# A change to a kernel

A Trainium2 kernel in raw Bass. Each change is traced through the code before it is run; then its result is given, and at the end why.

## The inputs

From the reference program:

~~~python
kernel_name = 'mk_audio_tower_d1_tok_audfeat1024_r4_93ba7c'
~~~

The reference program's inputs, by name, type and shape:

~~~text
x: float32 [32, 375, 256]
L0_tok_conv_w: float32 [256, 256, 2]
L0_tok_conv_b: float32 [256]
L0_tok_ln_gamma: float32 [256]
L0_tok_ln_beta: float32 [256]
L0_attn_W_q: float32 [256, 256]
L0_attn_W_k: float32 [256, 256]
L0_attn_W_v: float32 [256, 256]
L0_attn_W_o: float32 [256, 256]
L0_attn_W_down_kv: float32 [256, 64]
L0_attn_W_up_k: float32 [64, 256]
L0_attn_W_up_v: float32 [64, 256]
L0_ffn_gate_w: float32 [16, 256]
L0_ffn_Wg: float32 [16, 1024, 256]
L0_ffn_Wu: float32 [16, 1024, 256]
L0_ffn_Wd: float32 [16, 256, 1024]
L0_ffn_Sg: float32 [512, 256]
L0_ffn_Su: float32 [512, 256]
L0_ffn_Sd: float32 [256, 512]
~~~

## The kernel

This version passes the check below. Parts that the changes do not touch are left out, as marked.

~~~python
import numpy as np
import concourse.bass as bass
from concourse import mybir
from contextlib import ExitStack
F32, F16, I32 = mybir.dt.float32, mybir.dt.float16, mybir.dt.int32
ALU = mybir.AluOpType
ACT = mybir.ActivationFunctionType
AX = mybir.AxisListType
B, S, D = 32, 188, 256
HT = S // 2
TILES = 2 * B
T = B * S
NH, HD = 16, 16
E, CAP = 16, 2 * T // 16
FF, SF = 4 * D, 2 * D
DL = 64
ROW = D + E
WSCALE = 64.0
# ... lines 19 to 21 left out
CG = 4
CH = T // 8
NJ = CH // HT
SLOT_A, SLOT_B = 24, 32
SLOT_TILES = 6
# ... lines 27 to 37 left out
QE = 4
QC = QE * 64
HP = NH // 2
NS = 12
LEAD = 18
KR = 3 * HD
CW = 3 * 128
HS = CW // 2
TAIL = S - 128
MW = HP + 64
C_ID, C_ONES, C_LOW, C_DECAY = 0, 128, 256, 384
# ... lines 49 to 59 left out
class Chain:
    def __init__(self, eng, sem):
        self.eng, self.sem, self.base, self.n = eng, sem, 0, 0
# ... lines 63 to 68 left out
    def wait(self):
        self.eng.wait_ge(self.sem, self.base + self.n)
    def enter(self, i, per):
        self.start, self.per, self.n = self.base + self.n, per, 0
# ... lines 73 to 76 left out
def build(nc, x_t, conv_w, conv_b, gamma, beta, wq, wk_t, wv_t, wo, w_down, w_up_k, w_up_v, gate, s_g, s_u, s_d,
# ... lines 78 to 80 left out
    q_dram, k_dram = (nc.dram_tensor(f"{n}_halves", (B, 2, 2, 128, S), F16) for n in ("q", "k"))
    o_dram = nc.dram_tensor("weighed", (4, 128, S), F32)
    r_dram = nc.dram_tensor("inverse_sums", (NH, S), F32)
    ctx = ExitStack()
    with ctx:
# ... lines 86 to 90 left out
        bank = [PSUM[:, 512 * i:512 * (i + 1)] for i in range(8)]
        C = sb("constants", [128, C_ALL])
        ident = C[:, C_ID:C_ID + 128]
        H = sb("hidden", [128, TILES, D])
# ... lines 95 to 125 left out
        at2 = Place()
        QD, KD = ([at2(HP * CW, F16) for _ in range(2)] for _ in range(2))
        assert at2.at <= W_ALL
        at2.at = W_ALL
# ... lines 130 to 132 left out
        XTH, XTL = ([at2(2 * S, F16) for _ in range(2)] for _ in range(2))
        XF, QF, KF, VF = at2(2 * S), at2(2 * S), at2(2 * S), at2(2 * D)
        QS, KS2 = at2(4 * S, F16), at2(4 * S, F16)
        QX, KX = ([at2(HP * S, F16) for _ in range(2)] for _ in range(2))
        MAX = [at2(2 * HP + MW) for _ in range(2)]
        SC = [at2(S) for _ in range(4)]
        PT = at2(NS * S)
        OS = [at2(4 * S) for _ in range(2)]
        OD, RD, ON = at2(2 * S), at2(2 * S), at2(2 * S)
        SUMS, RS = at2(47), at2(47)
        OTH, OTL = at2(2 * S, F16), at2(2 * S, F16)
        AGGR2 = at2(4)
# ... lines 145 to 151 stand in the diff
        XR = [at3(2 * D) for _ in range(RING)]
        SCT = [Place(prep + (2 + j) * 2 * D)(CHUNK) for j in range(2)]
        PSC = at3(TILES * E)
        LT = [at3(CHUNK), Place(prep + 2 * D)(CHUNK)]
        LMAX, LSUM, LINV = ([at3(E) for _ in range(2)] for _ in range(3))
        SD2 = at3(TILES)
        XR += [Place(at3.at + i * 2 * D)(2 * D) for i in range(2)]
        A16, B16 = (Place(at3.at + i * CH)(8 * 128, F16) for i in range(2))
# ... lines 160 to 174 left out
        IDX = sb("slot_tokens", [128, E, SLOT_TILES], I32)
# ... lines 176 to 180 left out
        XG = [Place(4136)(SLOT_TILES * ROW), at6(SLOT_TILES * ROW)]
# ... lines 182 to 185 left out
        at6.at = 4136 + SLOT_TILES * ROW
# ... lines 187 to 193 left out
        def meet(eng):
            eng.drain().then_inc(engines_met, 1)
            met[id(eng)] = met.get(id(eng), 0) + 5
            eng.wait_ge(engines_met, met[id(eng)])
# ... lines 198 to 209 left out
        s_done, scaled, st_done, multiplied, shifted, exp_done, weighed = (
            sem(n) for n in ("scores_done", "max_done", "turned_scores_done", "multiplied", "max_taken", "exp_done", "weighed"))
        mt_done, mth_ready, mt_ready = sem("max_turned"), sem("max_hi_ready"), sem("max_lo_ready")
        xn_ready, xt_done, xf_ready, xtl_ready = (sem(n) for n in ("xn_ready", "xt_done", "xf_ready", "xtl_ready"))
        xth_ready, qh_ready, kh_ready = sem("xth_ready"), sem("qh_ready"), sem("kh_ready")
        q_done, qf_ready, ql_ready, k_done, kf_ready, kl_ready = (
            sem(n) for n in ("q_done", "qf_ready", "ql_ready", "k_done", "kf_ready", "kl_ready"))
        v_done, vf_ready, v_ready = sem("v_done"), sem("vf_ready"), sem("v_ready")
        os_ready, sums_inverse, on_ready, oth_ready, otl_ready, y_done, y_added, dve2 = (
            sem(n) for n in ("os_ready", "sums_inverse", "on_ready", "oth_ready", "otl_ready", "y_done", "y_added", "dve2"))
        q_out, k_out, o_out, od_in, sums_in, rs_out, rd_in = (
            sem(n) for n in ("q_out", "k_out", "o_out", "od_in", "sums_in", "rs_out", "rd_in"))
        s_in, st_in = [sem("s_in0"), sem("s_in1")], [sem("st_in0"), sem("st_in1")]
# ... lines 223 to 229 stand in the diff
            if not isinstance(count, int) or count > 0:
                eng.wait_ge(sem_, count)
        def ahead(b, par, j, lag):
            return b + (j + lag) // NS, (par + (j + lag) // NS) % 2, (j + lag) % NS
        def tiles_of(i):
            return [(u, (2 * i + u) // 3, (2 * i + u) % 3) for u in range(2)]
# ... lines 236 to 247 stand in the diff
            body(1, 1, 1)
            with eng.Fori(1, B // 4 - 1) as i:
                body(2 * i, 0, 2)
                body(2 * i + 1, 1, 2)
            body(B // 2 - 2, 0, 3)
            body(B // 2 - 1, 1, 3)
# ... lines 254 to 297 left out
        def rows_ready(eng, b):
            pooled = on_pool(b)
            eng.wait_ge(row_ready[pooled], sum(on_pool(a) == pooled for a in range(b + 1)))
        def normal_rows(eng, tensor_scalar, b):
            if b >= XRING:
                eng.wait_ge(rt_done, b - XRING + 1)
                eng.wait_ge(row_out[b % XRING], 32 * (b // XRING))
# ... lines 305 to 311 left out
        def turned_batches(s, late):
            first = 4 * s + 2 + 2 * late
            return range(first, min(first + 2, B))
        def in_two(eng, dst, src, landed):
            for rows in (slice(0, 80), slice(80, HT)):
                eng.dma_start(dst[rows], src[rows]).then_inc(landed, 16)
        def row_slots_out(eng, slots_):
            for i in slots_:
                eng.wait_ge(row_out[i], 32 * len(range(i, B, XRING)))
        passed = sem("waits_passed")
        def hold(eng):
            eng.sem_inc(passed, 1)
        @block.sync
        def _(sp):
            sp.dma_start(C[:, :], const).then_inc(const_in, 16)
            for dst, src in ((WKT, wk_t), (WVT, wv_t), (WDN, w_down)):
                sp.dma_start(dst.rearrange("p (c n) -> p c n", c=2), src.rearrange("(c p) n -> p c n", p=128)).then_inc(fold_in, 16)
            sp.dma_start(WUK[0:DL, :], w_up_k).then_inc(fold_in, 16)
            sp.dma_start(WUV[0:DL, :], w_up_v).then_inc(fold_in, 16)
            sp.dma_start(WS[:, W_CONV:W_Q].rearrange("p (c n) -> p c n", c=4), conv_w.rearrange("(c p) n -> p c n", p=128)).then_inc(conv_w_in, 16)
            for dst, src in ((BIAS, conv_b), (GAM, gamma), (BET, beta)):
                sp.dma_start(dst, src.rearrange("(a n) -> a n", a=1).broadcast_to((128, D))).then_inc(bias_in, 16)
            for j in range(RING):
                sp.dma_start(XS[j], x_t[j, :, :]).then_inc(x_in[j], 16)
            for o, src, c in ((W_Q, wq, 2), (W_O, wo, 2)):
                sp.dma_start(WS[:, o:o + 512].rearrange("p (c n) -> p c n", c=c), src.rearrange("(c p) n -> p c n", p=128)).then_inc(weights_in, 16)
            sp.dma_start(WS[:, W_GATE:W_SG].rearrange("p (c n) -> p c n", c=2), gate.rearrange("(c p) n -> p c n", p=128)).then_inc(weights_in, 16)
            for o, src, c in ((W_SG, s_g, 2), (W_SU, s_u, 2), (W_SD, s_d, 4)):
                sp.dma_start(WS[:, o:o + 1024].rearrange("p (c n) -> p c n", c=c), src.rearrange("(c p) n -> p c n", p=128)).then_inc(weights_in, 16)
# ... lines 341 to 349 left out
            for par in range(2):
                sp.dma_start(MT[par], blank[:, 0:HS]).then_inc(blanks_in, 16)
            for i in range(4, B // RING):
                load_x(i)
                for par in range(2):
                    v = (*QD, *KD, *V)[2 * (i - 4) + par] if i < 7 else None
# ... lines 356 to 372 stand in the diff
                    hold(sp)
                    sp.dma_start(dram[c, :, :, :, :].rearrange("l c p n -> p (l c) n"), halves.rearrange("p (m n) -> p m n", m=4)).then_inc(landed, 16)
            def spread_halves(b, par):
                c = b + 2
                if valid(c):
                    if isinstance(c, int) and c < 2:
                        sp.wait_ge(blanks_in, 16 * 9)
                    sp.wait_ge(q_out, 16 * c + 16)
# ... lines 381 to 401 stand in the diff
                    hold(sp)
                    at_least(sp, on_ready, c)
                    hold(sp)
                    heads = r_dram[:, :].rearrange("(j g) n -> g j n", g=4)
                    for g in range(4):
                        sp.dma_start(RD[64 * (g % 2):64 * (g % 2) + 64, g // 2 * S:(g // 2 + 1) * S],
                                     heads[g].unsqueeze(1).broadcast_to((4, HD, S))).then_inc(rd_in, 16)
                write(k_dram, b + 3, KS2, kl_ready, k_out)
# ... lines 410 to 448 left out
            def load(e, i):
                src = (e_g, e_u, e_d)[i]
                sp.dma_start(WST[:, i * 2048:(i + 1) * 2048], src[e, :, :]).then_inc(w_in[i], 16)
# ... lines 452 to 464 left out
        def _(pool):
            nc.gpsimd.memset(BROW, 0.0).then_inc(rows_set, 1)
            nc.gpsimd.memset(ONE16, 1.0).then_inc(rows_set, 1)
            def add_beta(g, par):
                pool.wait_ge(scale_done, CG * g + CG)
                tiles_ = bass.ts(g, CG) if not isinstance(g, int) else slice(CG * g, CG * g + CG)
                nc.gpsimd.tensor_tensor(H[0:HT, tiles_, :], LN[par][0:HT, :].rearrange("p (t n) -> p t n", t=CG),
                                        BET[0:HT, :].unsqueeze(1).broadcast_to((HT, CG, D)), ALU.add).then_inc(bet_done, 1)
# ... lines 473 to 484 left out
            def low(dst, src, hi, src_ready, c, ready):
                if valid(c):
                    pool.wait_ge(src_ready, c + 1)
                    nc.gpsimd.tensor_tensor(dst, src, hi, ALU.subtract).then_inc(ready, 1)
            def heads_out(c, par):
# ... lines 490 to 495 stand in the diff
                if valid(c):
                    pool.wait_ge(o_out, 16 * c + 16)
                    at_least(pool, on_ready, c)
                    hold(pool)
                    heads = o_dram[:, :, :].rearrange("g (j r) n -> (g j) r n", r=32)
                    for i in range(2):
                        nc.gpsimd.dma_start(OD[:, i * S:(i + 1) * S], heads[8 * i:8 * i + 8, 0:HD, :]).then_inc(od_in, 16)
            def divide(c):
                if valid(c):
                    pool.wait_ge(od_in, 32 * c + 32)
                    pool.wait_ge(rd_in, 64 * c + 64)
                    at_least(pool, otl_ready, c)
                    nc.gpsimd.tensor_tensor(ON, OD, RD, ALU.mult).then_inc(on_ready, 1)
                    pool.wait_ge(on_ready, c + 1)
                    at_least(pool, y_done, c)
# ... lines 511 to 523 stand in the diff
                pool.wait_ge(ready_in, count)
                nc.gpsimd.tensor_tensor(dst, f, hi, ALU.subtract).then_inc(ready, 1)
            pool.wait_ge(rstd2_done, 1)
            for b in range(XRING):
                if on_pool(b):
                    normal_rows(pool, nc.gpsimd.tensor_scalar, b)
            for s in range(STEPS):
# ... lines 531 to 535 left out
                if s == FIRST:
                    pool.wait_ge(rt_done, B)
# ... lines 538 to 552 left out
            def gather(par, m):
                n = slot_rows(m)
                nc.gpsimd.indirect_dma_start(
                    XG[par][0:n, m * ROW:(m + 1) * ROW], None, xtab[:, :],
                    bass.IndirectOffsetOnAxis(ap=IDXG[par][0:n, m:m + 1], axis=0)).then_inc(xg_in[par], 16)
# ... lines 558 to 611 left out
        def _(act):
            def copy(dst, src, scale=1.0):
                return nc.scalar.activation(dst, src, ACT.Copy, scale=scale)
            act.wait_ge(m1_done, 1)
            copy(M1[0:DL, :], bank[0][0:DL, 0:256]).then_inc(m1_copied, 1)
            for i in range(2):
                act.wait_ge(fold_done, i + 1)
                copy(WS[:, W_K + 512 * i:W_K + 512 * (i + 1)], bank[2 + i][:, :]).then_inc(fold_copied, 1)
            act.wait_ge(half_added, 4)
            copy(WH[:, W_CONV:W_Q], WS[:, W_CONV:W_Q], WSCALE).then_inc(hi_done, 1)
# ... lines 622 to 624 left out
            copy(BHI[32:33, :], BIAS[32:33, :], WSCALE).then_inc(hi_done, 1)
            def high_input(b, j):
# ... lines 627 to 629 left out
                copy(XH[j], XS[j]).then_inc(xh_ready, 1)
            def conv_group(g, par, age):
# ... lines 632 to 640 left out
                if age == 0:
                    act.wait_ge(weights_in, 16 * 6)
                    copy(WH[:, W_Q:W_GATE], WS[:, W_Q:W_GATE], WSCALE).then_inc(hi_done, 1)
                if age == 1:
                    copy(WH[:, W_GATE:], WS[:, W_GATE:], WSCALE).then_inc(hi_done, 1)
# ... lines 646 to 652 left out
            def exponential(b, par, n):
                c, cpar, i = ahead(b, par, n, -1)
                if valid(c):
                    act.wait_ge(shifted, NS * c + i + 1)
                    at_least(act, weighed, 4 * c + i // 3 - 1)
                    nc.scalar.activation(PT[:, i % 6 * 2 * S:(i % 6 + 1) * 2 * S], TB[i % 3], ACT.Exp).then_inc(exp_done, 1)
            def evacuate(full, from_, c, done, ready):
                if valid(c):
                    act.wait_ge(done, c + 1)
                    copy(full, from_[:, 0:2 * S]).then_inc(ready, 1)
            def high(hi, full, c, in_place, ready, stored=None):
                if valid(c):
                    act.wait_ge(in_place, c + 1)
                    if stored is not None:
                        at_least(act, stored, 16 * c)
                    copy(hi, full).then_inc(ready, 1)
            def x_norm(c):
# ... lines 670 to 672 left out
                    act.wait_ge(xt_done, c)
                hold(act)
                for qt in range(2):
                    t = 2 * c + qt
# ... lines 677 to 704 stand in the diff
                    for h2 in range(2):
                        copy(MT[par][32 * h2:32 * h2 + HP, :], XB[0:HP, h2 * HS:(h2 + 1) * HS], -1.0 / 16).then_inc(mth_ready, 1)
            def keep_heads(c, cpar, g):
                if valid(c):
                    act.wait_ge(weighed, 4 * c + g + 1)
                    if g == 0:
                        at_least(act, o_out, 16 * c - 16)
                        at_least(act, sums_in, 16 * c - 16)
                    copy(OS[cpar][:, g * S:(g + 1) * S], OB).then_inc(os_ready, 1)
# ... lines 714 to 744 stand in the diff
            def values_of_slots(q, n):
                act.wait_ge(hot_a, q + 1)
                ao = AO[q % 2][0:HT, :].rearrange("p (a j w) -> p a j w", a=SLOT_A, j=NJ)
                for j in range(2 * n, 2 * n + 2):
                    last = copy(ao[:, :, j], ao[:, :, j], C[0:HT, C_VAL + j:C_VAL + j + 1])
                last.then_inc(hot_row, 1)
            def high_rows(b):
                act.wait_ge(rt_done, b + 1)
                k, at = tokens(b)
                copy(TOKH[:, k, :, at], turned_rows(b)).then_inc(rth_ready, 1)
            high_rows(0)
            high_rows(1)
            for s in range(STEPS):
# ... lines 758 to 763 left out
                nc.scalar.activation(SGEL[s % 2], bank[2 * (s % 2)][:, 0:CHUNK], ACT.Gelu, scale=1.0 / WSCALE).then_inc(gel_ready, 1)
                if s in exp_steps:
                    for q in exp_steps[s]:
                        act.wait_ge(lsub_done, q + 1)
                        v = PSC[0:HT, q * 16 * E:(q + 1) * 16 * E]
                        nc.scalar.activation(v, v, ACT.Exp, scale=1.0 / WSCALE).then_inc(lexp_done, 1)
# ... lines 770 to 772 left out
                copy(SHH[k % 2][:, m * CHUNK:(m + 1) * CHUNK], SHF[m]).then_inc(hh_ready, 1)
                for b in turned_batches(s, 1):
                    high_rows(b)
                for q in quads_at(s, 0):
# ... lines 777 to 781 left out
                    copy(LT[q // 3], bank[quad_bank[q]][:, 0:CHUNK]).then_inc(lt_ready, 1)
                if s in (LOGITS + 2, LOGITS + 3):
# ... lines 784 to 786 left out
                    copy(SCT[i], bank[6 + i][:, 0:4 * HT]).then_inc(sct_ready, 1)
# ... lines 788 to 792 left out
            def high_weights(e, i, h, par):
                act.wait_ge(w_in[i], 16 * e + 16)
                c = slice((4 * i + h) * 512, (4 * i + h + 1) * 512)
                copy(WEH[par][:, c], WST[:, c], WSCALE).then_inc(wh_ready[i], 1)
            def high_tokens(e):
                for i in range(4):
                    act.wait_ge(xgt_done, 4 * e + i + 1)
                    c, t0, n = i % 2, 512 * (i // 2), (512, CAP - 512)[i // 2]
                    copy(XGH[:, c * CAP + t0:c * CAP + t0 + n], bank[6 + c][:, 0:n]).then_inc(xgh_ready, 1)
            def expert(e, par, first, last):
                for s in range(17):
                    if s < 16:
                        act.wait_ge(egu_done, 16 * e + s + 1)
                        act.wait_ge(ehf_ready, 16 * e + s + 1)
                        nc.scalar.activation(EGEL[s % 2], bank[2 * (s % 2)][:, 0:CHUNK], ACT.Gelu, scale=1.0 / WSCALE).then_inc(egel_ready, 1)
                    if s > 0:
                        n, m = (s - 1) // 8, (s - 1) % 8
                        act.wait_ge(ehf_ready, 16 * e + s + 2)
                        copy(HEH[:, m * CAP + n * CHUNK:m * CAP + (n + 1) * CHUNK], EHF[(s - 1) % RING]).then_inc(ehh_ready, 1)
# ... lines 812 to 822 left out
        def _(dve):
# ... lines 824 to 832 left out
            def low_weights(c0, c1, count):
                dve.wait_ge(hi_done, count)
                nc.vector.scalar_tensor_tensor(WL[:, c0:c1], WS[:, c0:c1], WSCALE, WH[:, c0:c1], ALU.mult, ALU.subtract).then_inc(lo_done, 1)
            low_weights(W_CONV, W_Q, 1)
            dve.wait_ge(hi_done, 2)
            nc.vector.scalar_tensor_tensor(BROW[32:33, :], BIAS[32:33, :], WSCALE, BHI[32:33, :], ALU.mult, ALU.subtract).then_inc(lo_done, 1)
# ... lines 839 to 898 left out
            for par in range(2):
                nc.vector.memset(MAX[par][:, 3 * HP:2 * HP + MW], 0.0).then_inc(cleared, 1)
            def low_max(c, par):
                if valid(c):
                    dve.wait_ge(mth_ready, 2 * c + 2)
                    for h2 in range(2):
                        p = 32 * h2
                        last = nc.vector.scalar_tensor_tensor(
                            MT[par][64 + p:64 + p + HP, :], XB[0:HP, h2 * HS:(h2 + 1) * HS], -1.0 / 16,
                            MT[par][p:p + HP, :], ALU.mult, ALU.subtract)
                    last.then_inc(mt_ready, 1)
# ... lines 910 to 914 left out
            def add_out(c):
                if valid(c):
                    dve.wait_ge(y_done, c + 1)
                    hold(dve)
                    both = H[0:HT, bass.ts(c, 2), :].rearrange("p t n -> p (t n)")
                    nc.vector.scalar_tensor_tensor(both, WB[0:HT, :], 1.0 / WSCALE, both, ALU.mult, ALU.add).then_inc(y_added, 1)
            def row_stats(c, qt):
                if valid(c):
                    dve.wait_ge(y_added, c + 1)
                    hold(dve)
                    nc.vector.bn_stats(STAT2[qt][0:HT, :], H[0:HT, 2 * c + qt, :]).then_inc(dve2, 1)
            def row_moments(c):
                if valid(c):
                    dve.wait_ge(dve2, 5 * c + 2)
                    hold(dve)
                    for qt in range(2):
                        nc.vector.bn_aggr(AGGR2[0:HT, 2 * qt:2 * qt + 2], STAT2[qt][0:HT, :]).then_inc(dve2, 1)
            def keep_moments(c):
                if valid(c):
                    dve.wait_ge(dve2, 5 * c + 4)
                    hold(dve)
                    nc.vector.tensor_copy(MV[0:HT, bass.ts(c, 2), :], hsplit(AGGR2[0:HT, :])).then_inc(dve2, 1)
            def row_max(b, par, n):
                c, cpar, i = ahead(b, par, n, LEAD - 1)
                if valid(c):
                    dve.wait_ge(s_done, NS * c + i + 1)
                    at_least(dve, scaled, NS * c + i - 1)
                    hold(dve)
                    for u, a, t in tiles_of(i):
                        last = nc.vector.tensor_tensor_reduce(
                            out=SC[i % 2 * 2 + u], in0=SB[i % 2][:, u * S:(u + 1) * S], in1=C[:, C_DECAY + t * S:C_DECAY + (t + 1) * S], scale=1.0,
                            scalar=-3e38, op0=ALU.mult, op1=ALU.max, accum_out=MAX[cpar][:, t * HP + a:t * HP + a + 1])
                    last.then_inc(scaled, 1)
            def times_decay(b, i):
                if valid(b):
                    dve.wait_ge(st_done, NS * b + i + 1)
                    at = C_DECAY + 2 * i % 3 * S
# ... lines 952 to 971 stand in the diff
            nc.vector.reciprocal(RSTD[0:HT, :, 0], SD2[0:HT, :]).then_inc(rstd2_done, 1)
            dve.wait_ge(rstd2_done, 1)
            def low_rows(b):
                dve.wait_ge(rth_ready, b + 1)
                k, at = tokens(b)
                nc.vector.tensor_tensor(TOKL[:, k, :, at], turned_rows(b), TOKH[:, k, :, at], ALU.subtract).then_inc(rtl_ready, 1)
            def logits_less_max(q):
# ... lines 979 to 984 left out
                nc.vector.tensor_tensor(exps, logits, most.unsqueeze(3).broadcast_to((HT, 4, 4, E)), ALU.subtract).then_inc(lsub_done, 1)
            def scores_of(q):
# ... lines 987 to 992 left out
                nc.vector.tensor_tensor(exps, exps, LINV[q % 2][0:HT, :].unsqueeze(2).broadcast_to((HT, 16, E)), ALU.mult).then_inc(score_ready, 1)
# ... lines 994 to 1028 left out
            def tokens_of_slots(half):
# ... lines 1030 to 1037 left out
                both = I32T.rearrange("p (q a) -> p q a", q=4)[:, 2 * half:2 * half + 2]
                step.link(nc.vector.tensor_reduce(both, offset.rearrange("p q c a -> p q a c"), AX.X, ALU.add))
            def list_half(half, experts_):
                for ei in experts_:
                    src = I32T[32 * ei:32 * ei + SLOT_B, :].rearrange("p (q m i) -> p q m i", m=SLOT_TILES, i=4)[:, 2 * half:2 * half + 2]
                    for i in range(4):
                        dst = IDX[32 * i:32 * i + 32, 8 * half:8 * half + 8, :].rearrange("p (q k) m -> p q k m", k=QE)[:, :, ei]
                        nc.vector.tensor_copy(dst, src[:, :, :, i]).then_inc(idx_listed, 1)
# ... lines 1046 to 1145 left out
            def low_tokens(e, par, steps):
# ... lines 1147 to 1153 left out
                rows = XG[par].rearrange("p (m n) -> p m n", n=ROW)[:, :, bass.ds(D + e, 1)]
                nc.vector.tensor_scalar(WT[par].unsqueeze(2), rows, 1.0 / (WSCALE * HSCALE), None, ALU.mult).then_inc(wt_ready, 1)
# ... lines 1156 to 1184 left out
        def _(pe):
            mm = nc.tensor.matmul
# ... lines 1187 to 1197 left out
            with pe.Fori(0, B // 4) as i:
                for par in range(2):
                    for j in range(2):
                        pe.wait_ge(xl_ready, 4 * i + 2 * par + j + 1)
                        xh, xl = XH[2 * par + j], XL[2 * par + j]
                        for qt in range(2):
                            t = 2 * j + qt
                            pe.wait_ge(gam_done, 2 * CG * i + CG * par + t + 1)
                            to = bank[CG * par + t][0:HT, 0:D]
                            mm(to, ONE16, BROW, start=True, stop=False)
                            n = 0
                            for c in range(4):
                                w = slice(W_CONV + c * D, W_CONV + (c + 1) * D)
                                x = slice(c * S + qt * HT, c * S + (qt + 1) * HT)
                                for a, w_ in split3(xh[:, x], xl[:, x], WH[:, w], WL[:, w]):
                                    last = mm(to, a, w_, start=False, stop=n == 11)
                                    n += 1
                            last.then_inc(conv_done, 1)
            meet(pe)
            def scores(b, par, n):
# ... lines 1218 to 1224 stand in the diff
                                  start=True, stop=True)
                    last.then_inc(s_done, 1)
            def take_max(b, par, n):
                c, cpar, i = ahead(b, par, n, -1)
                if valid(c):
# ... lines 1230 to 1233 left out
                    pe.wait_ge(multiplied, NS * c + i + 1)
                    for u, a, t in tiles_of(i):
                        last = mm(TB[i % 3][:, u * S:(u + 1) * S], block_tile(SEL, a, t), MT[cpar][:, 0:S],
                                  start=False, stop=True, skip_group_check=True)
                    last.then_inc(shifted, 1)
            def turned_scores(b, par, n):
# ... lines 1240 to 1246 stand in the diff
                                  QX[cpar][0:2 * KR, a * S:(a + 1) * S], start=u == 0, stop=False, skip_group_check=True)
                    last.then_inc(st_done, 1)
            def weigh(c, cpar, g):
                if not valid(c):
                    return
# ... lines 1252 to 1263 stand in the diff
                    n = 0
                    for k in range(2):
                        w = slice(w0 + k * D + g * 128, w0 + k * D + (g + 1) * 128)
                        x = slice(k * S, (k + 1) * S)
                        for w_, a in split3(WH[:, w], WL[:, w], XTH[par][:, x], XTL[par][:, x]):
                            last = mm(WB[:, g * S:(g + 1) * S], w_, a, start=n == 0, stop=n == 5)
# ... lines 1270 to 1285 stand in the diff
                    for k in range(2):
                        w = slice(W_O + k * D, W_O + (k + 1) * D)
                        x = slice(k * S + qt * HT, k * S + (qt + 1) * HT)
                        for a, w_ in split3(OTH[:, x], OTL[:, x], WH[:, w], WL[:, w]):
                            last = mm(WB[0:HT, qt * D:(qt + 1) * D], a, w_, start=n == 0, stop=n == 5)
                            n += 1
                last.then_inc(y_done, 1)
            def turn_x(c):
                for k in range(2):
                    for qt in range(2):
                        x = qt * D + k * 128
                        last = nc.tensor.transpose(XB[:, k * S + qt * HT:k * S + (qt + 1) * HT], XN[0:HT, x:x + 128], ident[0:HT, 0:HT])
                last.then_inc(xt_done, 1)
            def turn_max(c, par):
                for t in range(3):
                    last = nc.tensor.transpose(XB[0:MW, t * 128:(t + 1) * 128], MAX[par][:, t * HP:t * HP + MW], ident)
# ... lines 1302 to 1311 stand in the diff
                    project(b + 3, 1 - par, W_Q, q_done)
# ... lines 1313 to 1340 stand in the diff
                    if valid(b + 1):
                        pe.wait_ge(mt_ready, b + 2)
                    elif valid(b + 3):
                        pe.wait_ge(xf_ready, b + 4)
                    turn_x(b + 4)
            def batch(b, par):
                for n in range(NS):
# ... lines 1348 to 1394 left out
            def turned_logits(q):
                pe.wait_ge(rtl_ready, 8 * q + 8 if q < 2 else B)
# ... lines 1397 to 1410 left out
            def turn_scores(i):
                pe.wait_ge(score_ready, 2 * i + 2)
                pe.wait_ge(lsub_done, i + 3)
                for h in range(4):
                    at = (4 * i + h) * 8 * E
                    last = nc.tensor.transpose(bank[6 + i][:, h * HT:(h + 1) * HT], PSC[0:HT, at:at + 8 * E], ident[0:HT, 0:HT])
                last.then_inc(sct_done, 1)
            def hot_quarter(q):
# ... lines 1419 to 1421 left out
                for c in range(8):
                    to = slice(q % 2 * 8 * SLOT_A + c * SLOT_A, q % 2 * 8 * SLOT_A + (c + 1) * SLOT_A)
# ... lines 1424 to 1432 left out
            for s in range(STEPS):
# ... lines 1434 to 1449 left out
                if FIRST < s <= done:
                    pe.wait_ge(count_ready, s - FIRST)
                    mm(bank[7][:, 0:1], C[:, C_ONES:C_ONES + 128], COUNT, start=True, stop=True).then_inc(total_done, 1)
                if s == done + 2:
                    pe.wait_ge(slots, 2)
                    mm(bank[6][:, 0:1], C[:, C_ONES:C_ONES + 128], CGT, start=True, stop=True)
                    mm(bank[6][:, 1:2], C[:, C_LOW:C_LOW + 128], CEQ, start=True, stop=True).then_inc(gt_total, 1)
                if s == done + 5:
                    pe.wait_ge(slots, 9)
                    mm(bank[7][:, 0:1], C[:, C_LOW:C_LOW + 128], LASTC, start=True, stop=True).then_inc(offs_done, 1)
# ... lines 1460 to 1482 left out
            def expert(e, par, first, last_):
# ... lines 1484 to 1504 left out
                for m in range(SLOT_TILES):
                    rows = slot_rows(m)
# ... lines 1507 to 1524 left out
def constants():
# ... lines 1526 to 1531 left out
    for t in range(4):
        at = (t % 3 * 128 + p) % HS
        decay = np.exp(-0.01 * np.abs(at[:, None] - pos[None])) / 16 / WSCALE ** 2
        c[:, C_DECAY + t * S:C_DECAY + (t + 1) * S] = np.where(at[:, None] < S, decay, 0.0)
    c[:, C_VAL:C_VAL + 8] = p[:, None] + 1 + HT * np.arange(NJ)[None]
    c[:, C_BASE:C_BASE + 8] = CH * np.arange(8)[None] - 1
    c[:, C_BIT:C_BIT + 32] = 2.0 ** np.maximum(29 - np.arange(32), 0)
    c[:, C_EPS] = EPS
    c[:, C_EPS64] = EPS * WSCALE ** 2
    return c
def score_tables():
# ... lines 1543 to 1553 stand in the diff
    import concourse.bacc as bacc
    from concourse.bass_utils import run_bass_kernel_spmd
    a = np.asarray
    xp = np.pad(a(x), ((0, 0), (0, 1), (0, 0))).reshape(B, S, 4, 128).transpose(0, 3, 2, 1).reshape(B, 128, 4 * S)
# ... lines 1558 to 1567 stand in the diff
    }
    nc = bacc.Bacc("TRN2", target_bir_lowering=False, num_devices=1)
    data = {k: np.ascontiguousarray(a(v)) for k, v in data.items()}
    args = {k: nc.dram_tensor(k, v.shape, mybir.dt.from_np(v.dtype), kind="ExternalInput").ap() for k, v in data.items()}
    out = nc.dram_tensor("out", (T, D), F32, kind="ExternalOutput").ap()
    build(nc, **args, out=out)
    r = run_bass_kernel_spmd(nc, [data], core_ids=[0])
    return r.results[0]["out"].reshape(B, S, D)
~~~

## The check

Each version is built for the chip and then run in the instruction-level simulator with its race detector on. The run must end, and the outputs must be finite and agree with the reference within bounds. A version can fail by a data race, a semaphore race, a deadlock, NaN or inf, wrong values, a read of memory that it has not written, or a refusal by the build. The simulator fills memory that was never written with NaN and refuses most reads of bytes that still belong to an earlier tile. The race detector takes semaphore waits and drains, with what follows from them, as order. Queue order serves between TensorE's matmuls and transposes, except in the row-tile case below; on another engine it does not order a compute instruction's write after an earlier compute instruction's read, whatever the distance. It also counts as data races, when nothing orders them, two engines on one PSUM bank and 32-partition quadrant, reads included; two matmuls from different row tiles of one tiling mode into one bank and quadrant; and two Pool instructions in which different Q7 cores both read or both write the same 16 partitions, the cores being counted from each operand's start partition. A wait on an engine's compute instruction covers its earlier compute instructions. Most reads of SBUF or PSUM bytes last written under another tensor's name are refused, padding included.

## Change 1, to the kernel above

~~~diff
--- before.py
+++ after.py
@@ -145,7 +145,7 @@
         STAT2 = [at2(6) for _ in range(2)]
         at2.at = max(at2.at, at0.at)
         MT = [at2(HS, F16) for _ in range(2)]
-        V = [at2(3 * HP * 64) for _ in range(2)]
+        V = [at2(3 * HP * 32) for _ in range(2)]
         at3 = Place()
         TOKH, TOKL = (at3(2 * T, F16).rearrange("p (k c n) -> p k c n", k=KS, c=2) for _ in range(2))
         prep = at3.at
@@ -223,7 +223,7 @@
         blanks_in, cleared = sem("blanks_in"), sem("pads_cleared")
         SB = [bank[i][:, 0:2 * S] for i in range(2)]
         TB = [bank[2 + i][:, 0:2 * S] for i in range(3)]
-        OB, XB, WB = bank[5][:, 0:S], bank[6], bank[7]
+        OB, VB, XB, WB = bank[5][:, 0:S], bank[5][:, D:2 * D], bank[6], bank[7]
         def valid(b):
             return not isinstance(b, int) or 0 <= b < B
         def at_least(eng, sem_, count):
@@ -236,12 +236,12 @@
         def block_tile(blocks, a, t):
             return blocks[:, a * CW + t * 128:a * CW + (t + 1) * 128]
         def batches(eng, body):
-            for b in range(-4, 2):
+            for b in range(-4, 4):
                 body(b, b % 2)
-            with nc.Fori(1, B // 2 - 2, engines=bass.OrderedEngineSet([eng.engine]), head_slot={eng.engine: 0}) as i:
+            with nc.Fori(2, B // 2 - 2, engines=bass.OrderedEngineSet([eng.engine]), head_slot={eng.engine: 0}) as i:
                 body(2 * i, 0)
                 body(2 * i + 1, 1)
-            for b in range(B - 4, B + 2):
+            for b in range(B - 4, B + 3):
                 body(b, b % 2)
         def conv_groups(eng, body):
             body(0, 0, 0)
@@ -356,17 +356,18 @@
                     if v is not None:
                         sp.dma_start(v, value_rows if i == 6 else blank).then_inc(blanks_in, 16)
             meet(sp)
-            def rows(dram, c, h2, low):
-                return dram[c, low, :, :, :].rearrange("c (a h d) n -> h d (c a) n", h=2, d=HD)[h2]
-            def read(blocks, dense, dram, c, lows, par, landed):
-                for h2 in range(2):
-                    for r in range(3):
-                        p = h2 * KR + r * HD
-                        if blocks is not None:
-                            dst = blocks[par][p:p + HD, :].rearrange("p (a n) -> p a n", n=CW)[:, :, h2 * HS:h2 * HS + S]
-                        else:
-                            dst = dense[par][p:p + HD, :].rearrange("p (a n) -> p a n", n=S)
-                        sp.dma_start(dst, rows(dram, c, h2, lows[r])).then_inc(landed[par], 16)
+            def read(blocks, dense, dram, c, single, par, landed):
+                both = 1 - single // 2
+                if blocks is None:
+                    for low, r, n in ((1, single, 1), (0, both, 2)):
+                        src = dram[c, low, :, :, :].rearrange("h (d a) n -> (h d) (a n)", a=HP)
+                        sp.dma_start(dense[par][32 * r:32 * (r + n), :], src.unsqueeze(0).broadcast_to((n, 32, HP * S)) if n > 1 else src).then_inc(landed[par], 16)
+                else:
+                    for h2 in range(2):
+                        for r in range(3):
+                            p = 32 * r + HD * h2
+                            sp.dma_start(blocks[par][p:p + HD, :].rearrange("p (a n) -> p a n", n=CW)[:, :, h2 * HS:h2 * HS + S],
+                                         dram[c, int(r == single), h2, :, :].rearrange("(d a) n -> d a n", a=HP)).then_inc(landed[par], 16)
             def write(dram, c, halves, low_ready, landed):
                 if valid(c):
                     sp.wait_ge(low_ready, c + 1)
@@ -381,21 +382,22 @@
                     hold(sp)
                     at_least(sp, s_done, NS * (c - 1))
                     hold(sp)
-                    read(QD, None, q_dram, c, (0, 1, 0), par, s_in)
+                    read(QD, None, q_dram, c, 0, par, s_in)
                     sp.wait_ge(k_out, 16 * c + 16)
                     hold(sp)
-                    read(None, KX, k_dram, c, (0, 0, 1), par, s_in)
+                    read(None, KX, k_dram, c, 2, par, s_in)
                 if valid(b + 1):
                     at_least(sp, st_done, NS * b)
                     hold(sp)
-                    read(None, QX, q_dram, b + 1, (0, 1, 0), 1 - par, st_in)
+                    read(None, QX, q_dram, b + 1, 0, 1 - par, st_in)
+                    read(KD, None, k_dram, b + 1, 2, 1 - par, st_in)
                 c = b - 1
                 if valid(c):
                     sp.wait_ge(sums_inverse, c + 1)
                     hold(sp)
+                    at_least(sp, rd_in, 64 * c)
+                    hold(sp)
                     sp.dma_start(r_dram[:, :].rearrange("h (q n) -> (h q) n", q=4), RS[0:64, :]).then_inc(rs_out, 16)
-                if valid(b + 1):
-                    read(KD, None, k_dram, b + 1, (0, 0, 1), 1 - par, st_in)
                 write(q_dram, b + 3, QS, ql_ready, q_out)
                 if valid(c):
                     sp.wait_ge(rs_out, 16 * c + 16)
@@ -490,6 +492,8 @@
                 if valid(c):
                     pool.wait_ge(os_ready, 4 * c + 4)
                     hold(pool)
+                    at_least(pool, od_in, 32 * c)
+                    hold(pool)
                     nc.gpsimd.dma_start(SUMS[0:64, :], OS[par][HD:128:32, :].rearrange("j (g q n) -> j g q n", g=4, q=4)).then_inc(sums_in, 16)
                     nc.gpsimd.dma_start(o_dram[:, :, :].rearrange("g p n -> p g n"), OS[par].rearrange("p (g n) -> p g n", g=4)).then_inc(o_out, 16)
             def dense_heads(c):
@@ -511,13 +515,13 @@
                     hold(pool)
                     nc.gpsimd.tensor_copy(OTH, ON).then_inc(oth_ready, 1)
             def batch(b, par):
+                low(XTL[1 - par], XF, XTH[1 - par], xth_ready, b + 3, xtl_ready)
+                heads_out(b - 1, 1 - par)
+                divide(b - 2)
                 low(OTL, ON, OTH, oth_ready, b - 2, otl_ready)
-                heads_out(b - 1, 1 - par)
-                low(XTL[1 - par], XF, XTH[1 - par], xth_ready, b + 3, xtl_ready)
+                low(QS[:, 2 * S:4 * S], QF, QS[:, 0:2 * S], qh_ready, b + 3, ql_ready)
                 dense_heads(b - 1)
-                low(QS[:, 2 * S:4 * S], QF, QS[:, 0:2 * S], qh_ready, b + 3, ql_ready)
                 low(KS2[:, 2 * S:4 * S], KF, KS2[:, 0:2 * S], kh_ready, b + 3, kl_ready)
-                divide(b - 1)
             batches(pool, batch)
             meet(pool)
             def low_hidden(dst, f, hi, ready_in, count, ready):
@@ -677,28 +681,26 @@
                     last = nc.scalar.activation(XN[0:HT, qt * D:(qt + 1) * D], H[0:HT, t, :], ACT.Identity,
                                                 bias=MSCALED[0:HT, t, :], scale=RSTD[0:HT, t, :])
                 last.then_inc(xn_ready, 1)
-            def evacuate_values(c):
-                if valid(c):
-                    act.wait_ge(v_done, c + 1)
-                    copy(VF[:, 0:D], WB[:, 0:D], 1.0 / WSCALE)
-                    copy(VF[0:TAIL, D:2 * D], WB[0:TAIL, D:2 * D], 1.0 / WSCALE).then_inc(vf_ready, 1)
+            def evacuate_values(c, t):
+                if valid(c):
+                    act.wait_ge(v_done, 2 * c + t + 1)
+                    if t == 0:
+                        at_least(act, v_ready, 5 * c)
+                        copy(VF[:, 0:D], VB, 1.0 / WSCALE).then_inc(vf_ready, 1)
+                    else:
+                        copy(VF[0:TAIL, D:2 * D], WB[0:TAIL, D:2 * D], 1.0 / WSCALE).then_inc(vf_ready, 1)
             def values(c, par, h2):
                 if not valid(c):
                     return
                 if h2 == 0:
-                    act.wait_ge(vf_ready, c + 1)
+                    act.wait_ge(vf_ready, 2 * c + 2)
                     if isinstance(c, int) and c < 2:
                         act.wait_ge(blanks_in, 16 * 9)
                     at_least(act, weighed, 4 * c - 4)
-                to = V[par].rearrange("p (t a h w) -> p t a h w", t=3, a=HP, h=2)[:, :, :, h2, 0:HD]
-                first, second = (VF[:, w * D:(w + 1) * D].rearrange("p (a h d) -> p a h d", h=2, d=HD)[:, :, h2, :] for w in range(2))
-                if h2 == 0:
-                    copy(to[:, 0], first).then_inc(v_ready, 1)
-                    copy(to[0:TAIL, 1], second[0:TAIL]).then_inc(v_ready, 1)
-                else:
-                    copy(to[64:128, 1], first[0:64]).then_inc(v_ready, 1)
-                    copy(to[0:64, 2], first[64:128]).then_inc(v_ready, 1)
-                    copy(to[64:64 + TAIL, 2], second[0:TAIL]).then_inc(v_ready, 1)
+                for t, p0, n, q0, at in (((0, 0, 128, 0, 0), (1, 0, TAIL, 0, D)), ((1, 64, 64, 0, 0), (2, 0, 64, 64, 0), (2, 64, TAIL, 0, D)))[h2]:
+                    src = VF[q0:q0 + n, at:at + D].rearrange("p (a h d) -> p a h d", h=2, d=HD)[:, :, h2, :]
+                    dst = V[par][p0:p0 + n, :].rearrange("p (t a w) -> p t a w", t=3, w=32)[:, t, :, 0:HD]
+                    copy(dst, src).then_inc(v_ready, 1)
             def high_max(c, par):
                 if valid(c):
                     act.wait_ge(mt_done, c + 1)
@@ -714,31 +716,36 @@
             def batch(b, par):
                 for n in range(NS):
                     exponential(b, par, n)
-                    if n == 1:
-                        keep_heads(b - 1, 1 - par, 3)
-                    elif n % 3 == 1:
-                        keep_heads(b, par, (n - 4) // 3)
                     if n == 0:
                         evacuate(XF, XB, b + 3, xt_done, xf_ready)
                     elif n == 1:
                         if valid(b + 3) and valid(b + 1):
-                            act.wait_ge(v_done, b + 2)
+                            act.wait_ge(v_done, 2 * b + 4)
                         high(XTH[1 - par], XF, b + 3, xf_ready, xth_ready)
-                        evacuate_values(b + 1)
-                    elif n in (2, 3):
-                        values(b + 1, 1 - par, n - 2)
+                        keep_heads(b - 1, 1 - par, 3)
+                    elif n == 2:
+                        evacuate_values(b + 1, 1)
+                        values(b + 1, 1 - par, 0)
+                    elif n == 3:
+                        values(b + 1, 1 - par, 1)
                     elif n == 4:
                         evacuate(QF, WB, b + 3, q_done, qf_ready)
+                        keep_heads(b, par, 0)
                     elif n == 5:
                         high(QS[:, 0:2 * S], QF, b + 3, qf_ready, qh_ready, q_out)
                     elif n == 6:
                         evacuate(KF, WB, b + 3, k_done, kf_ready)
                     elif n == 7:
                         high(KS2[:, 0:2 * S], KF, b + 3, kf_ready, kh_ready, k_out)
+                        keep_heads(b, par, 1)
                     elif n == 8:
+                        high_max(b + 1, 1 - par)
+                    elif n == 9:
                         x_norm(b + 4)
                     elif n == 10:
-                        high_max(b + 1, 1 - par)
+                        keep_heads(b, par, 2)
+                    elif n == 11:
+                        evacuate_values(b + 2, 0)
             batches(act, batch)
             meet(act)
             nc.scalar.activation(SD2[0:HT, :], MV[0:HT, :, 1], ACT.Sqrt, bias=C[0:HT, C_EPS:C_EPS + 1]).then_inc(rstd2_in, 1)
@@ -952,20 +959,21 @@
                     nc.vector.tensor_tensor(TB[i % 3], TB[i % 3], C[:, at:at + 2 * S], ALU.mult).then_inc(multiplied, 1)
             def batch(b, par):
                 for n in range(NS):
-                    if n == 11:
-                        row_moments(b - 2)
+                    if n == 0:
+                        row_moments(b - 3)
                     row_max(b, par, n)
                     times_decay(b, n)
-                    if n == 5:
+                    if n == 0:
+                        keep_moments(b - 3)
+                    elif n == 5:
                         invert(b - 1)
                     elif n == 9:
+                        low_max(b + 1, 1 - par)
+                    elif n == 10:
                         add_out(b - 2)
-                    elif n == 10:
+                    elif n == 11:
                         row_stats(b - 2, 0)
                         row_stats(b - 2, 1)
-                    elif n == 11:
-                        keep_moments(b - 2)
-                        low_max(b + 1, 1 - par)
             batches(dve, batch)
             meet(dve)
             dve.wait_ge(rstd2_in, 1)
@@ -1218,7 +1226,7 @@
                 c, cpar, i = ahead(b, par, n, LEAD)
                 if valid(c):
                     if i == 0:
-                        pe.wait_ge(s_in[cpar], 96 * c + 192 - 96 * cpar)
+                        pe.wait_ge(s_in[cpar], 64 * c + 128 - 64 * cpar)
                     at_least(pe, scaled, NS * c + i - 1)
                     for u, a, t in tiles_of(i):
                         last = mm(SB[i % 2][:, u * S:(u + 1) * S], block_tile(QD[cpar][0:2 * KR, :], a, t), KX[cpar][0:2 * KR, a * S:(a + 1) * S],
@@ -1240,7 +1248,7 @@
                 c, cpar, i = ahead(b, par, n, 1)
                 if valid(c):
                     if i == 0:
-                        pe.wait_ge(st_in[cpar], 96 * c + 192 - 96 * cpar)
+                        pe.wait_ge(st_in[cpar], 64 * c + 128 - 64 * cpar)
                     at_least(pe, exp_done, NS * c + i - 2)
                     for u, a, t in tiles_of(i):
                         last = mm(TB[i % 3][:, u * S:(u + 1) * S], block_tile(KD[cpar][0:2 * KR, :], a, t),
@@ -1252,12 +1260,16 @@
                 if g == 0:
                     pe.wait_ge(v_ready, 5 * c + 5)
                 at_least(pe, os_ready, 4 * c + g)
+                if g == 3 and valid(c + 2):
+                    pe.wait_ge(vf_ready, 2 * c + 5)
                 pe.wait_ge(exp_done, NS * c + 3 * g + 3)
-                for t in range(3):
-                    for u in range(2):
-                        v = (t * HP + 2 * g + u) * 64
-                        p = (6 * g + 3 * u + t) % NS * S
-                        last = mm(OB[64 * u:64 * u + 64, :], V[cpar][:, v:v + 64], PT[:, p:p + S], start=t == 0, stop=t == 2)
+                for n in range(2):
+                    for k in range(4):
+                        a, h2 = 2 * g + k // 2, k % 2
+                        t, p0, rows = ((0, 0, 128), (2, 0, 128))[h2] if n == 0 else (1, 64 * h2, 64)
+                        v, p = (t * HP + a) * 32, (3 * a + t) % NS * S
+                        last = mm(OB[32 * k:32 * k + 32, :], V[cpar][p0:p0 + rows, v:v + 32], PT[p0:p0 + rows, p:p + S],
+                                  start=n == 0, stop=n == 1)
                 last.then_inc(weighed, 1)
             def project(c, par, w0, done):
                 for g in range(2):
@@ -1270,16 +1282,15 @@
                             n += 1
                 last.then_inc(done, 1)
             def project_values(c, par, t):
-                rows = (128, TAIL)[t]
+                rows, to = ((128, VB), (TAIL, WB[0:TAIL, D:2 * D]))[t]
                 n = 0
                 for k in range(2):
                     w = slice(W_V + k * D, W_V + (k + 1) * D)
                     x = slice(k * S + t * 128, k * S + t * 128 + rows)
                     for a, w_ in split3(XTH[par][:, x], XTL[par][:, x], WH[:, w], WL[:, w]):
-                        last = mm(WB[0:rows, t * D:(t + 1) * D], a, w_, start=n == 0, stop=n == 5)
+                        last = mm(to, a, w_, start=n == 0, stop=n == 5)
                         n += 1
-                if t == 1:
-                    last.then_inc(v_done, 1)
+                last.then_inc(v_done, 1)
             def project_out(c):
                 for qt in range(2):
                     n = 0
@@ -1302,10 +1313,14 @@
                 last.then_inc(mt_done, 1)
             def job(b, par, n):
                 if n == 0 and valid(b + 1):
+                    if valid(b - 3):
+                        pe.wait_ge(y_added, b - 2)
+                    else:
+                        pe.wait_ge(kf_ready, b + 3 if valid(b + 2) else B)
                     project_values(b + 1, 1 - par, 1)
                 if n == 3 and valid(b + 3):
                     if valid(b + 1):
-                        pe.wait_ge(vf_ready, b + 2)
+                        pe.wait_ge(vf_ready, 2 * b + 4)
                     else:
                         at_least(pe, kf_ready, b + 3)
                     pe.wait_ge(xtl_ready, b + 4)
@@ -1313,28 +1328,28 @@
                 if n == 5 and valid(b + 3):
                     pe.wait_ge(qf_ready, b + 4)
                     project(b + 3, 1 - par, W_K, k_done)
-                if n == 8 and valid(b - 2):
-                    if valid(b + 3):
-                        pe.wait_ge(kf_ready, b + 4)
-                    elif valid(b + 1):
-                        pe.wait_ge(vf_ready, b + 2)
-                    else:
-                        pe.wait_ge(y_added, b - 2)
-                    pe.wait_ge(otl_ready, b - 1)
-                    project_out(b - 2)
-                if n == 9 and valid(b + 1):
+                if n == 7 and valid(b + 1):
                     if isinstance(b, int) and b + 1 == 0:
                         pe.wait_ge(cleared, 2)
                     if valid(b + 3):
                         pe.wait_ge(xf_ready, b + 4)
                     pe.wait_ge(scaled, NS * b + 2 * NS)
                     turn_max(b + 1, 1 - par)
-                if n == 11 and valid(b + 2):
+                if n == 8 and valid(b - 2):
+                    if valid(b + 3):
+                        pe.wait_ge(kf_ready, b + 4)
+                    elif valid(b + 1):
+                        pe.wait_ge(vf_ready, 2 * b + 4)
+                    else:
+                        at_least(pe, y_added, b - 2)
+                    pe.wait_ge(otl_ready, b - 1)
+                    project_out(b - 2)
+                if n == 9 and valid(b + 2):
                     pe.wait_ge(xtl_ready, b + 3)
-                    if valid(b - 2):
-                        pe.wait_ge(y_added, b - 1)
-                    else:
-                        pe.wait_ge(kf_ready, b + 4)
+                    if valid(b + 1):
+                        pe.wait_ge(vf_ready, 2 * b + 4)
+                    if valid(b):
+                        pe.wait_ge(os_ready, 4 * b + 2)
                     project_values(b + 2, par, 0)
                 if n == 11 and valid(b + 4):
                     pe.wait_ge(xn_ready, b + 5)
@@ -1543,11 +1558,10 @@
     p, row = np.arange(128), np.arange(CW)
     inside = row % HS < S
     select = (p[:, None, None] % 32 == np.arange(HP)[None, :, None]) & (p[:, None, None] // 32 % 2 == row // HS) & inside
-    value_rows = np.zeros((128, 3, HP, 2, 32), np.float32)
-    for h2 in range(2):
-        value_rows[:, :, :, h2, HD] = (inside & (row // HS == h2)).reshape(3, 128).T[:, :, None]
+    value_rows = np.zeros((128, 3, HP, 32), np.float32)
+    value_rows[:, :, :, HD] = inside.reshape(3, 128).T[:, :, None]
     return {"select": (16.0 * select).astype(np.float16).reshape(128, HP * CW), "blank": np.zeros((128, HP * CW), np.float16),
-            "value_rows": value_rows.reshape(128, 3 * HP * 64)}
+            "value_rows": value_rows.reshape(128, 3 * HP * 32)}
 def kernel(x, L0_tok_conv_w, L0_tok_conv_b, L0_tok_ln_gamma, L0_tok_ln_beta, L0_attn_W_q, L0_attn_W_k, L0_attn_W_v,
            L0_attn_W_o, L0_attn_W_down_kv, L0_attn_W_up_k, L0_attn_W_up_v, L0_ffn_gate_w, L0_ffn_Wg, L0_ffn_Wu,
            L0_ffn_Wd, L0_ffn_Sg, L0_ffn_Su, L0_ffn_Sd):
@@ -1558,10 +1572,11 @@
     def experts(w, n):
         w = a(w)
         return w.reshape(E, w.shape[1], n, 128).transpose(0, 3, 2, 1).reshape(E, 128, n * w.shape[1])
+    by_pair = np.arange(D).reshape(HP, 2, HD).transpose(1, 2, 0).reshape(D)
     data = {
         "x_t": xp, "conv_w": a(L0_tok_conv_w).transpose(2, 1, 0).reshape(2 * D, D), "conv_b": L0_tok_conv_b,
-        "gamma": L0_tok_ln_gamma, "beta": L0_tok_ln_beta, "wq": a(L0_attn_W_q), "wk_t": a(L0_attn_W_k).T,
-        "wv_t": a(L0_attn_W_v).T, "wo": a(L0_attn_W_o), "w_down": L0_attn_W_down_kv, "w_up_k": a(L0_attn_W_up_k),
+        "gamma": L0_tok_ln_gamma, "beta": L0_tok_ln_beta, "wq": a(L0_attn_W_q)[:, by_pair], "wk_t": a(L0_attn_W_k).T,
+        "wv_t": a(L0_attn_W_v).T, "wo": a(L0_attn_W_o), "w_down": L0_attn_W_down_kv, "w_up_k": a(L0_attn_W_up_k)[:, by_pair],
         "w_up_v": L0_attn_W_up_v, "gate": a(L0_ffn_gate_w).T, "s_g": a(L0_ffn_Sg).T, "s_u": a(L0_ffn_Su).T,
         "s_d": a(L0_ffn_Sd).T, "e_g": experts(L0_ffn_Wg, 2), "e_u": experts(L0_ffn_Wu, 2),
         "e_d": experts(L0_ffn_Wd, 8), "const": constants(), **score_tables(),
~~~

### Trace

1. The hunks in order:
- `V` shrinks from 1536 to 768 elements.
- `VB` is bank 5, columns 256..511, beside `OB` (columns 0..187).
- `batches` runs -4..3, then i=2..13, then 28..34.
- `read` lays QD/KD/QX/KX out as rows 32r+16h2 and issues fewer DMAs. KD loads earlier.
- New waits cover `r_dram` (`rd_in`) and `o_dram` (`od_in`).
- Pool runs `divide(b - 2)` after `heads_out(b - 1)`.
- ACT splits the value evacuation: `v_done` and `vf_ready` now count two per batch, and `high_max` moves to n=8.
- DVE moves `row_moments`/`keep_moments` to b-3, n=0, and `low_max` to n=9.
- PE has 64-per-batch score waits, 32-column weighing, and jobs moved to n=7 and n=9.
- Host side: `value_rows`, and `by_pair` on wq and w_up_k.

2. Do the layouts agree? `by_pair` orders columns as h*128+d*8+a. `project` puts half h in `g`, and `write` stores [low, h, p, n]. Dense reads `"h (d a) n -> (h d) (a n)"`: the stride of d is 8S and of h is 128S = 16*8S, so it merges. Blocks put pair half h2 at rows 32r+16h2, the same rows. For Q, single=0 gives low at r=0 and high at r=1,2. For K, single=2 gives high at r=0,1 and low at r=2. The products are ql*kh, qh*kh and qh*kl, the three wanted. Dense Q has both=1, so rows 32:96 are high; dense K has both=0, so rows 0:64 are high. A 2-D destination with a 3-D broadcast source also stands in the kept RD load. Values agree.

3. DMA counts: blocks 6 DMAs, dense 2, so 8*16=128 per batch and parity. The wait `64 * c + 128 - 64 * cpar` gives 128 for c=0, 128 for c=1, 256 for c=2 and 256 for c=3. These are full totals. KD[1-par] now loads after `st_done >= 12b`, which covers batch b-1, its last reader. `k_out` for b+1 was waited on one batch before. Blank loads were awaited at b=-2, before KD's first load at b=-1.

4. Weighing. V is [t, a, 32] with 16 values, a one at column 16, then zeros. h2=0 takes t=0 (128 rows) and t=1 rows 0..63. h2=1 takes t=2 (128 rows) and t=1 rows 64..127. HS=192 makes this exact, and positions 188..191 have zero ones. `values` writes t=1 at 64..127 from 0..63, t=2 at 0..63 from 64..127, and the tail at 64..123: five increments, matching `5 * c + 5`. Output quadrant k holds head 2a+h2 with its sum at row 16, as `OS[par][HD:128:32, :]` expects.

5. Do row tiles collide? At n=1 the matmuls use row tile 0 for k=0,2 and row tile 64 for k=1,3. Each quadrant meets only one 64-row tile, on every g. The 128-row matmuls are another tiling mode. The Trainium skill's PSUM page makes `first_mm` clear bank × written quadrants only, so start on quadrant 1 leaves quadrant 0's bits. The four groups are sound.

6. Bank 5 sharing, the riskiest place. `VB` for b+2 is written at PE n=9 after `vf_ready >= 2b+4` and `os_ready >= 4b+2`. ACT may not be reading OB then: heads 0 and 1 are kept. Could `weigh(b, 2)` already be issued, so that its keep is in flight? It needs exp_done 12b+9, from exponential i=8 at ACT n=9, which needs `take_max` i=8 at PE n=9. Its call site is left out; the ACT keep at n=10 matches a weigh at n=10. If so, ACT reads VB only at n=11, after waiting `weighed >= 4b+3`, so weigh 2 is finished. `weigh(b, 3)` waits `vf_ready >= 2b+5`, exactly evacuation (b+2, 0). `weigh(0, 0)` against the read of VB for c=1: exp_done 3 comes after ACT batch -1. No printed line gives a collision.

7. v_done order: (c,0) at batch c-2 n=9, (c,1) at c-1 n=0, giving 2c+1 and 2c+2. ACT evacuates at c-2 n=11 and c-1 n=2. VF's first half is overwritten after `v_ready >= 5c`, so `values(c-1)` is done; its tail half lies behind the same wait. XTH[1-par] is overwritten after `v_done >= 2b+4`, its last reader; XTL follows through xth_ready.

8. WB: n=0 of batch b follows project_out(b-3), closed by `y_added >= b-2`. For b<3, `kf_ready >= b+3` covers K of b+2. At n=3, `vf_ready >= 2b+4`. At n=8, kf_ready, or vf_ready for b=29,30, or y_added b-2 for b=31..33. Each names the prior reader.

9. XB and max: turn_max(b+1) at n=7 needs scaled 12b+24. DVE row_max has lag 17, so at n=6 i=11, from scores at PE n=5. It is available. MT[1-par] was last read by take_max of b-1 i=11, which ACT's exponential at n=0 waited for through `shifted`, before n=8. low_max at n=9 follows both mth increments, and turn_x waits mt_ready b+2.

10. Pool chain. heads_out(b-1) overwrites SUMS before any wait on rd_in for b-2. Is invert(b-2) ordered? os_ready 4b needs exp i=11 of b-1, which needs `multiplied` 12b from DVE batch b-1 n=11, after invert at n=5. A wait on an engine's compute instruction covers its earlier compute instructions, so it is closed. RD: on_ready b-1.

11. Cycles: SP batch b waits on divide(b-2), which needs rd_in of b-2 from SP batch b-1. PE n=8 waits otl_ready b-1, which needs os_ready 4b from ACT n=1, and XTH at that n needs PE n=0. PE n=0 needs DVE batch b-1 n=10. DVE n=5 invert needs sums from heads_out and nothing of PE n=7. No cycle appears.

12. DVE tail: dve2 runs stats 2, moments 2, keep 1. Moments(c) at batch c+3 n=0 wait 5c+2, keep 5c+4, and stats(c+1) come at n=11 behind them. The last batch 34 handles c=31. Symbolic b covers 4..27, so b-3>=1 and b+4<=31.

13. Forecast: no fault follows from the printed lines. The riskiest new access is VB in bank 5 beside OB, closed by `pe.wait_ge(os_ready, 4 * b + 2)` and `pe.wait_ge(vf_ready, 2 * c + 5)`. The remaining doubt is the unprinted place of weigh(b, 2), where a PSUM conflict would be the failure.

Verdict before the run: it passes the check (chance of passing: 77 in 100).

### Result

The version passed the check. It also gave the right result on a Trainium2 chip.

## Why change 1 passed

A near version failed with a data race:

~~~text
RaceCondition: Single-core race (core 0)
WRITE(weighed) without proper synchronization with prior op READ(weighed) that updates od_in to 16, but this WRITE only waited on od_in >= 0. Both are SDMA packets (numbered per (queue, engine) ring, over the whole run, in the order their producers registered them): prior is packets on SWDGE queue 0 (qPoolDynamic) engines 4,5,6,7,8,9,10,11 (#2 on engine 0); current is packets on SWDGE queue 0 (qPoolDynamic) engines 0,1,2,3,4,5,6,7,8,9,10,11,12,13,14,15 (#5 on engine 0): the two DMAs spray these bytes over their engines differently (or the simulator does not know which engine moves which byte o [cut]
[cut]
~~~

From that version to this one:

~~~diff
--- before.py
+++ after.py
@@ -396,4 +396,6 @@
                     sp.wait_ge(sums_inverse, c + 1)
                     hold(sp)
+                    at_least(sp, rd_in, 64 * c)
+                    hold(sp)
                     sp.dma_start(r_dram[:, :].rearrange("h (q n) -> (h q) n", q=4), RS[0:64, :]).then_inc(rs_out, 16)
                 write(q_dram, b + 3, QS, ql_ready, q_out)
@@ -490,4 +492,6 @@
                 if valid(c):
                     pool.wait_ge(os_ready, 4 * c + 4)
+                    hold(pool)
+                    at_least(pool, od_in, 32 * c)
                     hold(pool)
                     nc.gpsimd.dma_start(SUMS[0:64, :], OS[par][HD:128:32, :].rearrange("j (g q n) -> j g q n", g=4, q=4)).then_inc(sums_in, 16)
~~~

The easiest place to break is the single `o_dram` buffer. Pool now runs `heads_out(b - 1)` before `divide(b - 2)`, whereas the old body ended with `divide(b - 1)`. Its `pool.wait_ge(od_in, 32 * c + 32)` therefore stood before the next batch's write. With `divide` moved, that protection comes too late, and `at_least(pool, od_in, 32 * c)` replaces it. Each `dense_heads` issues two reads of 16, so 32c means batch c-1 is fully read.

The near version lacked that line. Its message names a WRITE of `weighed` against the READ that brings `od_in` to 16, with only `od_in >= 0` waited. This is likely `heads_out(1)` against the first read of `dense_heads(0)`. Both are on the Pool queue, but they spray over engines differently (4 to 11 against 0 to 15). The Trainium skill's DMA page says that nothing orders DMAs across engines, so the completion semaphore has to.

`r_dram` lost the same cover: its write followed `sums_inverse`, whose chain went through Pool's old `divide`. `at_least(sp, rd_in, 64 * c)` restores it, with four reads of 16 per batch. No message shows that second race (not run).

The trace in hindsight. The forecast was right. Step 10 decided it: it asked what orders the rewrites of `o_dram` and `r_dram`, and found `od_in` 32(b-1) and `rd_in` 64(b-1). Both recount correctly for c = b-1. It did not say that moving `divide` had removed the old order, and step 13 ranked `VB` in bank 5 as riskiest instead.

Step 6 rested on the unprinted call sites of `take_max` and `weigh`. The pass settles in the checker that `weigh(b, 2)` does not conflict with the new `VB` writes, and that the cycles sought in step 11 do not arise.

To carry over. When a call holding a completion wait moves behind the next write of a single DRAM buffer, check that the rewrite itself waits for all the earlier reads. Sharing a DMA queue does not order DMAs spread over different engines.
